# A change to a kernel

A Trainium2 kernel in raw Bass for eight cores. Each change is traced through the code before it is run; then its result is given, and at the end why.

## The inputs

From the reference program:

~~~python
kernel_name = 'mk_seq_postln_d1_jaxref_1024_1702a1'
def setup_inputs(seed: int = 0):
    np.random.seed(seed)
    _w = jnp.asarray
    def _L0_attn_setup():
        import jax, jax.numpy as jnp
        import numpy as np
        NUM_HEADS = 16
        key = jax.random.key(seed)
        ks = jax.random.split(key, 5)
        B, L, D = (2, 2048, 1024)
        x = jax.random.normal(ks[0], (B, L, D), dtype=jnp.float32)
        s = 1.0 / np.sqrt(D)
        Wqkv_w = jax.random.normal(ks[1], (3 * D, D), dtype=jnp.float32) * s
        Wqkv_b = jax.random.normal(ks[2], (3 * D,), dtype=jnp.float32) * 0.01
        out_w = jax.random.normal(ks[3], (D, D), dtype=jnp.float32) * s
        out_b = jax.random.normal(ks[4], (D,), dtype=jnp.float32) * 0.01
        return {'x': x, 'Wqkv_w': Wqkv_w, 'Wqkv_b': Wqkv_b, 'out_w': out_w, 'out_b': out_b}
    _L0_attn_in = _L0_attn_setup()
    def _L0_ffn_setup():
        import jax, jax.numpy as jnp
        import numpy as np
        DIM = 1024
        HIDDEN = 3072
        SCALE = 1.0 / 127.0
        def _dequant(w_int, dtype):
            return w_int.astype(dtype) * jnp.asarray(SCALE, dtype)
        key = jax.random.key(seed)
        k_x, k_g, k_u, k_d = jax.random.split(key, 4)
        x = jax.random.normal(k_x, (4, 2048, DIM), dtype=jnp.float32)
        w_gate = jax.random.randint(k_g, (HIDDEN, DIM), -127, 128, dtype=jnp.int32)
        w_up = jax.random.randint(k_u, (HIDDEN, DIM), -127, 128, dtype=jnp.int32)
        w_down = jax.random.randint(k_d, (DIM, HIDDEN), -127, 128, dtype=jnp.int32)
        return {'x': x, 'w_gate': w_gate, 'w_up': w_up, 'w_down': w_down}
    _L0_ffn_in = _L0_ffn_setup()
    _d = {
        "L0_attn_x": _L0_attn_in["x"],
        "L0_attn_Wqkv_w": _L0_attn_in["Wqkv_w"],
        "L0_attn_Wqkv_b": _L0_attn_in["Wqkv_b"],
        "L0_attn_out_w": _L0_attn_in["out_w"],
        "L0_attn_out_b": _L0_attn_in["out_b"],
        "L0_ffn_w_gate": _L0_ffn_in["w_gate"],
        "L0_ffn_w_up": _L0_ffn_in["w_up"],
        "L0_ffn_w_down": _L0_ffn_in["w_down"],
    }
    _x0 = _d["L0_attn_x"]
    _d["L0_attn_x"] = jax.random.normal(jax.random.fold_in(jax.random.key(seed), 1), (16, 2048, 1024), dtype=_x0.dtype)
    del _x0
    return _d
~~~

## The kernel

This version passes the check below.

~~~python
import contextlib
import numpy as np
import concourse.bass as bass
import concourse.mybir as mybir
from concourse.bass_utils import run_bass_kernel_spmd
F32 = mybir.dt.float32
BF16 = mybir.dt.bfloat16
I32 = mybir.dt.int32
AF = mybir.ActivationFunctionType
ALU = mybir.AluOpType
P = 128
D = 1024
DC = D // P
H3 = 3072
H3C = H3 // P
HEADS = 16
L = 2048
SEQS = 2
CHUNKS = SEQS * L // P
TILES = CHUNKS // 4
SCALE_K = 0.125
SQ = 1.0 / 127.0
EPS = 1e-5
SC, YO, ST = 2, 5, 7
SEMAPHORES = (
    "const", "cols", "vb", "ob", "wo0", "wo1", "xf0", "xf1", "xr0", "xr1", "tm0", "tm1", "fm0", "fm1",
    "xs0", "xs1", "xs2", "xs3", "wqa0", "wqa1", "wqa2", "wqa3", "wqb0", "wqb1", "wqb2", "wqb3", "wv0", "wv1",
    "cv2", "cv3", "cv4", "cv5", "cvd",
    "pair0", "pair1", "pair2", "pair3", "pair4", "pair5",
    "wd0", "wd1", "wd2", "wd3", "wd4", "wd5", "wd6",
    "lf0", "lf1", "lt0", "lt1", "lt2", "lt3", "out0", "out1", "out2",
    "proj", "aev", "dev", "kscale", "sc", "mask", "y", "yev", "S", "Sev", "kz", "kl", "ktev",
    "op", "xob", "res", "sq", "mean", "var", "sqrt", "rstd", "ln", "x1y",
    "g", "u", "silu", "h", "dn", "last",
)
def at_slot(h):
    return 8 * (h // 8) + 4 * (h % 2) + (h % 8) // 2
def s_evacs(G):
    return 2 * (G - G // 16)
GROUPS = 24 * TILES
def slot_of(N):
    return (N - 18) // 6 - 1, (N - 18) % 6
def bank_of(N):
    if N < 8:
        return N
    if N < 18:
        return (N + 1) % 2
    G, k = slot_of(N)
    par = G % 2
    return 1 - par if k in (2, 4) else par
def score_bank(G):
    return 1 - bank_of(18 + 6 * G)
def by_act(N):
    return N % 24 < 16 and N % 2 == 0
def evacuated(N):
    if N >= GROUPS:
        return ("h" if N % 2 else "silu"), (N - GROUPS) // 2 + 1
    T, idx = N // 24, N % 24
    if by_act(N):
        return "aev", 8 * T + idx // 2 + 1
    return "dev", 16 * T + (idx // 2 + 1 if idx < 16 else idx - 7)
def bank_free(N):
    if N < 18:
        return evacuated({8: 1, 9: 0}.get(N, N - 2))
    G, k = slot_of(N)
    if k == 1:
        return evacuated(N - 1)
    if k == 2 and G + 1 < CHUNKS:
        return "mask", 2 * (G + 1) + 1
    return evacuated(N - 3 if k == 2 else N - 2)
def gu_bank(f, hc):
    if f == 0 and hc < 12:
        return bank_of(GROUPS + 2 * hc)
    return 4 * (f % 2) + 2 * (hc % 2)
def up_bank(f, hc):
    if f == 0 and hc < 12:
        return bank_of(GROUPS + 2 * hc + 1)
    return gu_bank(f, hc) + 1
def dn_bank(f, cc):
    side = f % 2 if cc >= 2 else 1 - f % 2
    return 4 * side + 2 * (cc % 2)
WD_LOADS = [(0, 4), (4, 8), (8, 12), (12, 16), (16, 19), (19, 21), (21, 24)]
WD_OF = [i for i, (a, b) in enumerate(WD_LOADS) for _ in range(a, b)]
def build_core_program():
    nc = bass.Bass("TRN2", target_bir_lowering=False, dynamic_dma_scratch_size=8192)
    x_h = nc.dram_tensor("x", [SEQS * L, D], F32, kind="ExternalInput").ap()
    xT_h = nc.dram_tensor("xT", [TILES, P, DC, 512], F32, kind="ExternalInput").ap()
    wqa_h = nc.dram_tensor("wqa", [4, P, 2048], F32, kind="ExternalInput").ap()
    wqb_h = nc.dram_tensor("wqb", [4, P, DC * 256], F32, kind="ExternalInput").ap()
    wv_h = nc.dram_tensor("wv", [2, P, DC * 512], F32, kind="ExternalInput").ap()
    cols_h = nc.dram_tensor("cols", [P, 16], F32, kind="ExternalInput").ap()
    vb_h = nc.dram_tensor("vb", [1, D], F32, kind="ExternalInput").ap()
    wo_h = nc.dram_tensor("wo", [2, P, DC * 512], F32, kind="ExternalInput").ap()
    ob_h = nc.dram_tensor("ob", [1, D], F32, kind="ExternalInput").ap()
    wgu_h = nc.dram_tensor("wgu", [6, P, 8192], I32, kind="ExternalInput").ap()
    wd_h = nc.dram_tensor("wd", [P, H3C * D], I32, kind="ExternalInput").ap()
    out_h = nc.dram_tensor("out", [SEQS * L, D], F32, kind="ExternalOutput").ap()
    wgu_scr = nc.dram_tensor("wgu_scr", [4, P, 8192], BF16, kind="Internal").ap()
    wd_scr = nc.dram_tensor("wd_scr", [P, H3C * D], BF16, kind="Internal").ap()
    x1t_scr = nc.dram_tensor("x1t_scr", [CHUNKS, P, D], BF16, kind="Internal").ap()
    x1y_scr = nc.dram_tensor("x1y_scr", [CHUNKS * 4, 32, 4, 256], BF16, kind="Internal").ap()
    probe = nc.alloc_sbuf_tensor("_base_probe", [P, 4], F32)
    top = [nc.lookup_mloc(probe).addr]
    def put(name, shape, dtype, offset):
        return nc.alloc_sbuf_tensor_at(name, shape, dtype, offset=offset)
    def at(name, shape, dtype):
        o = (top[0] + 63) // 64 * 64
        n = 1
        for s in shape[1:]:
            n *= s
        top[0] = o + n * mybir.dt.size(dtype)
        return put(name, shape, dtype, o), o
    wqa, base = at("wqa_bf", [P, DC, 8, P], BF16)
    wqb, _ = at("wqb_bf", [P, 4, DC, 256], BF16)
    wv, _ = at("wv_bf", [P, 2, DC, 512], BF16)
    pairs = [None, None]
    pairs += [put("wgu%d" % j, [P, 2, DC, 512], BF16, base + 16384 * (j - 2)) for j in (2, 3, 4)]
    pairs[0], _ = at("wgu0", [P, 2, DC, 512], BF16)
    pairs[1], _ = at("wgu1", [P, 2, DC, 512], BF16)
    wo, base = at("wo_bf", [P, 2, DC, 512], BF16)
    pairs.append(put("wgu5", [P, 2, DC, 512], BF16, base))
    qk0, h_base = at("qk0", [P, 16, 512], BF16)
    v0, _ = at("v0", [P, 4, D], BF16)
    h_fm = put("h_fm", [P, H3C, 512], BF16, h_base)
    v1, wd_base = at("v1", [P, 4, D], BF16)
    qk1, _ = at("qk1", [P, 16, 512], BF16)
    at_sb, _ = at("at_sb", [P, HEADS, P], BF16)
    k_tm, _ = at("k_tm", [P, D], BF16)
    kz, _ = at("kz", [P, D], BF16)
    kl, _ = at("kl", [P, 2, 4, 256], BF16)
    y_fm, _ = at("y_fm", [P, DC, P], BF16)
    x1y, _ = at("x1y", [P, 2, D], BF16)
    S_sb, _ = at("S_sb", [P, DC, P], BF16)
    vb_bc, _ = at("vb_bc", [P, D], BF16)
    ob_bc, _ = at("ob_bc", [P, D], BF16)
    top[0] = wd_base + H3C * D * 2
    wd = put("wd_bf", [P, H3C, D], BF16, wd_base)
    qk, v = (qk0, qk1), (v0, v1)
    x_fm, base = at("x_fm", [P, 2, DC, 512], BF16)
    x1_fm = put("x1_fm", [P, 2, 16, DC, 32], BF16, base)
    h1f, _ = at("h1f", [P, 3, D], F32)
    xr, base = at("xr", [P, 2, D], F32)
    x1_in = put("x1_in", [P, 4, D], BF16, base)
    x1_tm, _ = at("x1_tm", [P, 2, D], BF16)
    silu_s, _ = at("silu_s", [P, 2, 512], BF16)
    sqs, _ = at("sqs", [P, D], BF16)
    mask, _ = at("mask", [P, P], BF16)
    cols, _ = at("cols_sb", [P, 16], F32)
    ones, _ = at("ones", [1, P], BF16)
    zeros, _ = at("zeros", [1, 512], BF16)
    eps, _ = at("eps", [P, 1], F32)
    stats, _ = at("stats", [P, 3, 8], F32)
    assert top[0] <= 229376, top[0]
    ps = nc.alloc_psum_tensor("ps", [P, 8, 512], F32)
    mask4 = mask[:].unsqueeze(1).to_broadcast([P, 4, P])
    mask12 = mask[:].unsqueeze(1).to_broadcast([P, 12, P])
    def two(b):
        return ps[:, b:b + 2, :].rearrange("p a n -> p (a n)")
    with contextlib.ExitStack() as ctx:
        sem = {n: ctx.enter_context(nc.semaphore(n)) for n in SEMAPHORES}
        block = ctx.enter_context(nc.Block())
        @block.tensor
        def _(e):
            def projection(T, idx):
                N = 24 * T + idx
                b = bank_of(N)
                if idx == 0:
                    e.wait_ge(sem["xf%d" % (T % 2)], 16 * ((T + 1) // 2))
                name, count = bank_free(N)
                e.wait_ge(sem[name], count)
                if idx < 16:
                    j = (idx - 8) // 2
                    if T == 0 and idx % 2 == 0:
                        e.wait_ge(sem["wqb%d" % j], 16)
                    for kc in range(DC):
                        w = wqa[:, kc, idx, :] if idx < 8 else wqb[:, j, kc, (idx % 2) * P:(idx % 2 + 1) * P]
                        ins = e.matmul(ps[:, b, :], w,
                                       x_fm[:, T % 2, kc, :], start=(kc == 0), stop=(kc == DC - 1))
                else:
                    n2, s = (idx - 16) // 4, idx % 4
                    if T == 0 and s == 0:
                        e.wait_ge(sem["wv%d" % n2], 16)
                    for kc in range(DC):
                        ins = e.matmul(ps[:, b, :], x_fm[:, T % 2, kc, s * P:(s + 1) * P],
                                       wv[:, n2, kc, :], start=(kc == 0), stop=(kc == DC - 1))
                ins.then_inc(sem["proj"], 1)
            def first_projections():
                for st in range(4):
                    e.wait_ge(sem["xs%d" % st], 16)
                    e.wait_ge(sem["wqa%d" % st], 16)
                    for j in range(8):
                        for kc in (2 * st, 2 * st + 1):
                            ins = e.matmul(ps[:, j, :], wqa[:, kc, j, :], x_fm[:, 0, kc, :],
                                           start=(kc == 0), stop=(kc == DC - 1))
                        if st == 3:
                            ins.then_inc(sem["proj"], 1)
            def gate(f, hc):
                n = 24 * f + hc
                b = gu_bank(f, hc)
                if hc == 0:
                    e.wait_ge(sem["lf%d" % (f % 2)], 64 * (f // 2 + 1))
                if f == 0 and hc % 4 == 0:
                    e.wait_ge(sem["pair%d" % (hc // 4)], 16)
                if f == 0 and hc < 12:
                    name, count = bank_free(GROUPS + 2 * hc)
                    e.wait_ge(sem[name], count)
                elif f == 0 and hc == 12:
                    e.wait_ge(sem["silu"], hc)
                elif f == 0 and hc == 13:
                    e.wait_ge(sem["mask"], 2 * CHUNKS)
                elif hc < 2:
                    e.wait_ge(sem["res"], CHUNKS + 4 * (f - 1) + hc + 1)
                else:
                    e.wait_ge(sem["silu"], n - 1)
                for kc in range(DC):
                    ins = e.matmul(ps[:, b, :], pairs[hc // 4][:, 0, kc, (hc % 4) * P:(hc % 4 + 1) * P],
                                   x1_fm[:, f % 2, :, kc, :], start=(kc == 0), stop=(kc == DC - 1))
                ins.then_inc(sem["g"], 1)
            def up(f, hc):
                n = 24 * f + hc
                b = up_bank(f, hc)
                if f == 0 and hc < 12:
                    name, count = bank_free(GROUPS + 2 * hc + 1)
                    e.wait_ge(sem[name], count)
                elif f == 0 and hc == 12:
                    e.wait_ge(sem["h"], hc)
                elif hc >= 2 and not (f == 0 and hc == 13):
                    e.wait_ge(sem["h"], n - 1)
                for kc in range(DC):
                    ins = e.matmul(ps[:, b, :], pairs[hc // 4][:, 1, kc, (hc % 4) * P:(hc % 4 + 1) * P],
                                   x1_fm[:, f % 2, :, kc, :], start=(kc == 0), stop=(kc == DC - 1))
                ins.then_inc(sem["u"], 1)
            def fill(G, k):
                T, idx = G // 4, 6 * (G % 4) + k
                if T < TILES - 1:
                    projection(T + 1, idx)
                elif idx % 2 == 0:
                    gate(0, idx // 2)
                else:
                    up(0, idx // 2)
            def scores(G):
                T, c = G // 4, G % 4
                if c == 0:
                    for N in (24 * T + 14, 24 * T + 15):
                        name, count = evacuated(N)
                        e.wait_ge(sem[name], count)
                name, count = evacuated(17 + 6 * G)
                e.wait_ge(sem[name], count)
                if G > 0:
                    e.wait_ge(sem["mask"], 2 * G)
                for h in range(HEADS):
                    r0, q = 64 * (h % 2), (h % 8) // 2
                    b = SC + 2 * (h // 8) + h % 2 - 1 if h > 7 or h % 2 else score_bank(G)
                    ins = e.matmul(ps[:, b, q * P:(q + 1) * P],
                                   qk[T % 2][r0:r0 + 64, 8 + h // 2, c * P:(c + 1) * P],
                                   qk[T % 2][r0:r0 + 64, h // 2, c * P:(c + 1) * P],
                                   start=(q == 0), stop=(q == 3), skip_group_check=True)
                    if h % 8 == 7:
                        ins.then_inc(sem["sc"], 1)
            def attend(G):
                T, c, g = G // 4, G % 4, G % 16
                if G > 0:
                    e.wait_ge(sem["res"], G)
                if g > 0:
                    e.wait_ge(sem["Sev"], s_evacs(G))
                    for pair in range(DC):
                        e.matmul(ps[:, YO + pair // 4, (pair % 4) * P:(pair % 4 + 1) * P],
                                 S_sb[:, pair, :], qk[T % 2][:, pair, c * P:(c + 1) * P],
                                 start=(pair % 4 == 0), stop=False, skip_group_check=True)
                e.wait_ge(sem["mask"], 2 * G + 2)
                name, count = evacuated(24 * T + 20 + c)
                e.wait_ge(sem[name], count)
                for h in range(HEADS):
                    r0, pair = 64 * (h % 2), h // 2
                    ins = e.matmul(ps[r0:r0 + 64, YO + pair // 4, (pair % 4) * P:(pair % 4 + 1) * P],
                                   v[T % 2][:, c, h * 64:(h + 1) * 64], at_sb[:, at_slot(h), :],
                                   start=(g == 0 and pair % 4 == 0), stop=True, skip_group_check=True)
                ins.then_inc(sem["y"], 1)
            def update_state(G):
                T, c, g = G // 4, G % 4, G % 16
                if g == 15:
                    return
                e.wait_ge(sem["ktev"], G + 1)
                if g == 0:
                    if G > 0:
                        e.wait_ge(sem["Sev"], s_evacs(G - 1))
                    e.matmul(ps[:, ST, :], ones[0:1, :], zeros[0:1, :], start=True, stop=True,
                             skip_group_check=True)
                for h in range(HEADS):
                    r0, pair = 64 * (h % 2), h // 2
                    ins = e.matmul(ps[r0:r0 + 64, ST, pair * 64:(pair + 1) * 64],
                                   k_tm[:, h * 64:(h + 1) * 64], v[T % 2][:, c, h * 64:(h + 1) * 64],
                                   start=False, stop=(g == 14), skip_group_check=True)
                ins.then_inc(sem["S"], 1)
            def out_projection(G):
                e.wait_ge(sem["yev"], G + 1)
                for n2 in range(2):
                    if G == 0:
                        e.wait_ge(sem["wo%d" % n2], 16)
                    for kc in range(DC):
                        ins = e.matmul(ps[:, YO + n2, :], y_fm[:, kc, :], wo[:, n2, kc, :],
                                       start=(kc == 0), stop=(kc == DC - 1))
                ins.then_inc(sem["op"], 1)
            def down(f, cc):
                b = dn_bank(f, cc)
                n = CHUNKS + 4 * f + cc
                if cc >= 2:
                    e.wait_ge(sem["h"], 24 * f + 21 + cc)
                elif f > 0:
                    e.wait_ge(sem["res"], n - 1)
                elif cc == 0:
                    e.wait_ge(sem["res"], CHUNKS)
                else:
                    e.wait_ge(sem["Sev"], s_evacs(CHUNKS - 1))
                if n == 2 * CHUNKS - 1:
                    for n2 in range(2):
                        for hc in range(H3C):
                            ins = e.matmul(ps[:, b + n2, :], h_fm[:, hc, cc * P:(cc + 1) * P],
                                           wd[:, hc, n2 * 512:(n2 + 1) * 512],
                                           start=(hc == 0), stop=(hc == H3C - 1))
                        ins.then_inc(sem["dn"], 1)
                    return
                for hc in range(H3C):
                    if cc == 0:
                        e.wait_ge(sem["h"], 24 * f + hc + 1)
                        if f == 0:
                            e.wait_ge(sem["wd%d" % WD_OF[hc]], 16)
                    for n2 in range(2):
                        ins = e.matmul(ps[:, b + n2, :], h_fm[:, hc, cc * P:(cc + 1) * P],
                                       wd[:, hc, n2 * 512:(n2 + 1) * 512],
                                       start=(hc == 0), stop=(hc == H3C - 1))
                ins.then_inc(sem["dn"], 1)
            e.wait_ge(sem["const"], 6)
            first_projections()
            for idx in range(8, 24):
                projection(0, idx)
                if idx == 18:
                    scores(0)
            for G in range(CHUNKS):
                fill(G, 0)
                attend(G)
                update_state(G)
                if G + 1 < CHUNKS:
                    scores(G + 1)
                fill(G, 1)
                fill(G, 2)
                fill(G, 3)
                out_projection(G)
                fill(G, 4)
                fill(G, 5)
            for hc in range(12, H3C):
                gate(0, hc)
                up(0, hc)
            for f in range(TILES):
                for hc in range(H3C if f else 0):
                    gate(f, hc)
                    up(f, hc)
                for cc in range(4):
                    down(f, cc)
        @block.vector
        def _(e):
            def evacuation(N):
                T, idx = N // 24, N % 24
                e.wait_ge(sem["proj"], N + 1)
                if idx < 16:
                    i = (idx + 8) % 16
                    e.tensor_scalar(qk[T % 2][:, i, :], ps[:, bank_of(N), :], SCALE_K if idx < 8 else 1.0,
                                    cols[:, i:i + 1], ALU.mult, ALU.add).then_inc(sem["dev"], 1)
                else:
                    n2, s = (idx - 16) // 4, idx % 4
                    e.tensor_tensor(v[T % 2][:, s, n2 * 512:(n2 + 1) * 512], ps[:, bank_of(N), :],
                                    vb_bc[:, n2 * 512:(n2 + 1) * 512], ALU.add).then_inc(sem["dev"], 1)
            def hidden(f, hc):
                n = 24 * f + hc
                e.wait_ge(sem["silu"], n + 1)
                e.wait_ge(sem["u"], n + 1)
                e.tensor_tensor(h_fm[:, hc, :], silu_s[:, n % 2, :], ps[:, up_bank(f, hc), :],
                                ALU.mult).then_inc(sem["h"], 1)
            def fill(G, k):
                T, idx = G // 4, 6 * (G % 4) + k
                if T < TILES - 1:
                    if not by_act(idx):
                        evacuation(24 * (T + 1) + idx)
                elif idx % 2:
                    hidden(0, idx // 2)
            def causal(G, part):
                e.wait_ge(sem["sc"], 2 * G + part + 1)
                if part == 0:
                    e.tensor_tensor(at_sb[:, 0:4, :], ps[:, score_bank(G), :].rearrange("p (b q) -> p b q", q=P),
                                    mask4, ALU.mult).then_inc(sem["mask"], 1)
                else:
                    e.tensor_tensor(at_sb[:, 4:16, :],
                                    ps[:, SC:SC + 3, :].rearrange("p a (b q) -> p (a b) q", q=P),
                                    mask12, ALU.mult).then_inc(sem["mask"], 1)
            def turn_k(t):
                T, c = t // 4, t % 4
                for N in (24 * T + 6, 24 * T + 7):
                    name, count = evacuated(N)
                    e.wait_ge(sem[name], count)
                if t > 0:
                    e.wait_ge(sem["kl"], 256 * t)
                e.transpose(kz[:].rearrange("p (j f b) -> p j f b", j=4, b=32),
                            qk[T % 2][:, 8:16, c * P:(c + 1) * P].rearrange("p f (j a) -> p j f a", a=32),
                            ).then_inc(sem["kz"], 1)
            def residual(G):
                e.wait_ge(sem["op"], G + 1)
                e.wait_ge(sem["xob"], G + 1)
                if G > 2:
                    e.wait_ge(sem["ln"], G - 2)
                e.scalar_tensor_tensor(h1f[:, G % 3, :], two(YO), 1.0, xr[:, G % 2, :], ALU.mult, ALU.add,
                                       accum_out=stats[:, G % 3, 0:1]).then_inc(sem["res"], 1)
            def residual2(f, cc):
                n = CHUNKS + 4 * f + cc
                q = 4 * f + cc
                e.wait_ge(sem["dn"], q + 1)
                e.wait_ge(sem["lt%d" % cc], 16 * (f + 1))
                if q > 2:
                    e.wait_ge(sem["out%d" % (n % 3)], 16 * (q // 3))
                else:
                    e.wait_ge(sem["ln"], n - 2)
                e.scalar_tensor_tensor(h1f[:, n % 3, :], two(dn_bank(f, cc)), SQ * SQ, x1_in[:, cc, :],
                                       ALU.mult, ALU.add,
                                       accum_out=stats[:, n % 3, 0:1]).then_inc(sem["res"], 1)
            def last_residual(half):
                n = 2 * CHUNKS - 1
                st = stats[:, n % 3, :]
                e.wait_ge(sem["dn"], 4 * TILES + half)
                if half == 0:
                    e.wait_ge(sem["lt3"], 16 * TILES)
                    e.wait_ge(sem["out%d" % (n % 3)], 16 * ((n - CHUNKS) // 3))
                c = slice(half * 512, (half + 1) * 512)
                e.scalar_tensor_tensor(h1f[:, n % 3, c], ps[:, dn_bank(TILES - 1, 3) + half, :], SQ * SQ, x1_in[:, 3, c],
                                       ALU.mult, ALU.add, accum_out=st[:, 2 * half:2 * half + 1]).then_inc(sem["res"], 1)
            def last_moments():
                n = 2 * CHUNKS - 1
                st = stats[:, n % 3, :]
                m = 2 * n
                e.wait_ge(sem["res"], n + 1)
                e.wait_ge(sem["sq"], n + 1)
                e.tensor_scalar(st[:, 4:5], st[:, 0:1], 1.0 / D, None, ALU.mult).then_inc(sem["mean"], 1)
                e.tensor_scalar(st[:, 6:7], st[:, 1:2], EPS, None, ALU.add).then_inc(sem["mean"], 1)
                last_residual(1)
                e.wait_ge(sem["res"], n + 2)
                e.wait_ge(sem["mean"], m + 2)
                e.scalar_tensor_tensor(st[:, 4:5], st[:, 2:3], 1.0 / D, st[:, 4:5],
                                       ALU.mult, ALU.add).then_inc(sem["mean"], 1)
                e.wait_ge(sem["mean"], m + 3)
                e.tensor_scalar_mul(st[:, 3:4], st[:, 4:5], -1.0).then_inc(sem["mean"], 1)
                e.wait_ge(sem["mean"], m + 4)
                e.scalar_tensor_tensor(st[:, 6:7], st[:, 4:5], st[:, 3:4], st[:, 6:7],
                                       ALU.mult, ALU.add).then_inc(sem["var"], 1)
                e.wait_ge(sem["sqrt"], n + 1)
                e.reciprocal(st[:, 7:8], st[:, 5:6]).then_inc(sem["rstd"], 1)
                e.wait_ge(sem["rstd"], n + 1)
                e.tensor_scalar(h1f[:, n % 3, 512:], h1f[:, n % 3, 512:], st[:, 3:4], st[:, 7:8],
                                ALU.add, ALU.mult).then_inc(sem["last"], 1)
            def moments(n):
                st = stats[:, n % 3, :]
                e.wait_ge(sem["res"], n + 1)
                e.tensor_scalar_mul(st[:, 2:3], st[:, 0:1], -1.0 / (D * D)).then_inc(sem["mean"], 1)
                e.tensor_scalar_mul(st[:, 3:4], st[:, 0:1], -1.0 / D).then_inc(sem["mean"], 1)
                e.wait_ge(sem["mean"], 2 * n + 2)
                e.wait_ge(sem["sq"], n + 1)
                e.scalar_tensor_tensor(st[:, 4:5], st[:, 0:1], st[:, 2:3], st[:, 1:2],
                                       ALU.mult, ALU.add).then_inc(sem["var"], 1)
            def reciprocal(n):
                e.wait_ge(sem["sqrt"], n + 1)
                e.reciprocal(stats[:, n % 3, 6:7], stats[:, n % 3, 5:6]).then_inc(sem["rstd"], 1)
            def turn_x1(G):
                e.wait_ge(sem["ln"], G + 1)
                if G > 1:
                    e.wait_ge(sem["fm%d" % (G % 2)], 16 * (G // 2))
                e.transpose(x1y[:, G % 2, :], x1_tm[:, G % 2, :]).then_inc(sem["x1y"], 1)
            e.wait_ge(sem["cols"], 16)
            e.tensor_scalar_mul(cols[:, 8:16], cols[:, 8:16], SCALE_K).then_inc(sem["kscale"], 1)
            e.wait_ge(sem["const"], 6)
            e.wait_ge(sem["kscale"], 1)
            for idx in (1, 3, 5, 7):
                evacuation(idx)
            turn_k(0)
            for idx in (9, 11, 13, 15):
                evacuation(idx)
            e.wait_ge(sem["vb"], 16)
            evacuation(16)
            evacuation(17)
            evacuation(18)
            causal(0, 0)
            evacuation(19)
            causal(0, 1)
            evacuation(20)
            turn_k(1)
            evacuation(21)
            evacuation(22)
            evacuation(23)
            for G in range(CHUNKS):
                fill(G, 0)
                if G + 1 < CHUNKS:
                    causal(G + 1, 0)
                fill(G, 1)
                if G + 1 < CHUNKS:
                    causal(G + 1, 1)
                fill(G, 2)
                fill(G, 3)
                if G + 2 < CHUNKS:
                    turn_k(G + 2)
                if G > 0:
                    turn_x1(G - 1)
                residual(G)
                fill(G, 4)
                moments(G)
                fill(G, 5)
                reciprocal(G)
            for f in range(TILES):
                for hc in range(0 if f else 12, H3C):
                    hidden(f, hc)
                    if f == 0 and hc == 13:
                        turn_x1(CHUNKS - 1)
                    if f > 0 and hc == 1:
                        reciprocal(CHUNKS + 4 * f - 1)
                for cc in range(4 if f < TILES - 1 else 3):
                    residual2(f, cc)
                    moments(CHUNKS + 4 * f + cc)
                    if cc < 3:
                        reciprocal(CHUNKS + 4 * f + cc)
            last_residual(0)
            last_moments()
        @block.scalar
        def _(e):
            def evacuation(N):
                T, idx = N // 24, N % 24
                i = (idx + 8) % 16
                e.wait_ge(sem["proj"], N + 1)
                e.activation(qk[T % 2][:, i, :], ps[:, bank_of(N), :], AF.Identity, bias=cols[:, i:i + 1],
                             scale=SCALE_K if idx < 8 else 1.0).then_inc(sem["aev"], 1)
            def silu(f, hc):
                n = 24 * f + hc
                e.wait_ge(sem["g"], n + 1)
                if n > 1:
                    e.wait_ge(sem["h"], n - 1)
                e.activation(silu_s[:, n % 2, :], ps[:, gu_bank(f, hc), :], AF.Silu,
                             scale=SQ).then_inc(sem["silu"], 1)
            def fill(G, k):
                T, idx = G // 4, 6 * (G % 4) + k
                if T < TILES - 1:
                    if by_act(idx):
                        evacuation(24 * (T + 1) + idx)
                elif idx % 2 == 0:
                    silu(0, idx // 2)
            def square(n):
                e.wait_ge(sem["res"], n + 1)
                e.activation(sqs[:], h1f[:, n % 3, :], AF.Square, scale=1.0 / 32.0,
                             accum_out=stats[:, n % 3, 1:2]).then_inc(sem["sq"], 1)
            def root(n):
                e.wait_ge(sem["var"], n + 1)
                e.activation(stats[:, n % 3, 5:6], stats[:, n % 3, 4:5], AF.Sqrt,
                             bias=eps[:]).then_inc(sem["sqrt"], 1)
            def k_tokens(G):
                e.wait_ge(sem["kl"], 256 * (G + 1))
                if G > 0:
                    e.wait_ge(sem["S"], s_evacs(G) // 2)
                e.activation(k_tm[:].rearrange("p (f i b) -> p f i b", f=DC, b=32),
                             kl[:, G % 2, :, :].rearrange("p i (f b) -> p f i b", b=32),
                             AF.Copy).then_inc(sem["ktev"], 1)
            e.wait_ge(sem["kscale"], 1)
            e.wait_ge(sem["const"], 6)
            for idx in range(0, 16, 2):
                evacuation(idx)
            k_tokens(0)
            for G in range(CHUNKS):
                fill(G, 0)
                e.wait_ge(sem["y"], G + 1)
                e.activation(y_fm[:].rearrange("p a n -> p (a n)"), two(YO), AF.Copy).then_inc(sem["yev"], 1)
                if (G + 1) % 16 > 0:
                    e.wait_ge(sem["S"], s_evacs(G + 1) // 2)
                    for r0 in (0, 64):
                        e.activation(S_sb[r0:r0 + 64, :, r0:r0 + 64],
                                     ps[r0:r0 + 64, ST, :].rearrange("p (a d) -> p a d", d=64),
                                     AF.Copy).then_inc(sem["Sev"], 1)
                fill(G, 2)
                if G + 1 < CHUNKS:
                    k_tokens(G + 1)
                fill(G, 4)
                square(G)
                root(G)
            for f in range(TILES):
                for hc in range(0 if f else 12, H3C):
                    silu(f, hc)
                    if f > 0 and hc == 1:
                        root(CHUNKS + 4 * f - 1)
                for cc in range(4 if f < TILES - 1 else 3):
                    square(CHUNKS + 4 * f + cc)
                    if cc < 3:
                        root(CHUNKS + 4 * f + cc)
            n = 2 * CHUNKS - 1
            st = stats[:, n % 3, :]
            for half in range(2):
                e.wait_ge(sem["res"], n + 1 + half)
                e.activation(sqs[:, half * 512:(half + 1) * 512], h1f[:, n % 3, half * 512:(half + 1) * 512],
                             AF.Square, scale=1.0 / 32.0,
                             accum_out=st[:, 1 + 4 * half:2 + 4 * half]).then_inc(sem["sq"], 1)
            e.wait_ge(sem["sq"], n + 2)
            e.wait_ge(sem["var"], n + 1)
            e.activation(st[:, 5:6], st[:, 5:6], AF.Sqrt, bias=st[:, 6:7]).then_inc(sem["sqrt"], 1)
            e.wait_ge(sem["last"], 1)
            e.dma_start(out=out_h[(CHUNKS - 1) * P:, 512:], in_=h1f[:, n % 3, 512:]).then_inc(sem["last"], 16)
            e.wait_ge(sem["last"], 17)
        @block.gpsimd
        def _(e):
            def load_x_fm(T):
                if T > 1:
                    e.wait_ge(sem["proj"], 24 * (T - 1))
                e.dma_start(out=x_fm[:, T % 2, :, :], in_=xT_h[T],
                            max_dma_last_dim=8192).then_inc(sem["xf%d" % (T % 2)], 16)
            def convert(k):
                if k < 16:
                    c = slice((k % 4) * 2048, (k % 4 + 1) * 2048)
                    e.dma_start(out=wgu_scr[k // 4][:, c], in_=wgu_h[2 + k // 4][:, c],
                                max_dma_last_dim=8192).then_inc(sem["cv%d" % (2 + k // 4)], 16)
                elif k < 28:
                    c = slice((k - 16) * 2048, (k - 15) * 2048)
                    e.dma_start(out=wd_scr[:, c], in_=wd_h[:, c],
                                max_dma_last_dim=8192).then_inc(sem["cvd"], 16)
            def add_bias(G):
                e.wait_ge(sem["xr%d" % (G % 2)], 16 * (G // 2 + 1))
                e.tensor_tensor(xr[:, G % 2, :], xr[:, G % 2, :], ob_bc[:], ALU.add).then_inc(sem["xob"], 1)
            def normalise(n, dest):
                st = stats[:, n % 3, :]
                e.wait_ge(sem["rstd"], n + 1)
                e.tensor_scalar(dest, h1f[:, n % 3, :], st[:, 3:4], st[:, 6:7],
                                ALU.add, ALU.mult).then_inc(sem["ln"], 1)
            for st in range(4):
                e.dma_start(out=x_fm[:, 0, 2 * st:2 * st + 2, :], in_=xT_h[0][:, 2 * st:2 * st + 2, :],
                            max_dma_last_dim=8192).then_inc(sem["xs%d" % st], 16)
                e.dma_start(out=wqa[:, 2 * st:2 * st + 2, :, :], in_=wqa_h[st],
                            max_dma_last_dim=8192).then_inc(sem["wqa%d" % st], 16)
            e.memset(mask[:], 1.0).then_inc(sem["const"], 1)
            e.wait_ge(sem["const"], 1)
            e.affine_select(out=mask[:], in_=mask[:], compare_op=ALU.is_ge, fill=0.0, base=0,
                            pattern=[[1, P]], channel_multiplier=-1).then_inc(sem["const"], 1)
            e.memset(ones[:], 1.0).then_inc(sem["const"], 1)
            e.memset(zeros[:], 0.0).then_inc(sem["const"], 1)
            e.memset(eps[:], EPS).then_inc(sem["const"], 1)
            e.memset(S_sb[:], 0.0).then_inc(sem["const"], 1)
            for j in range(4):
                e.dma_start(out=wqb[:, j, :, :], in_=wqb_h[j],
                            max_dma_last_dim=8192).then_inc(sem["wqb%d" % j], 16)
            e.dma_start(out=vb_bc[:], in_=vb_h.partition_broadcast(P)).then_inc(sem["vb"], 16)
            for n2 in range(2):
                e.dma_start(out=wv[:, n2, :, :], in_=wv_h[n2],
                            max_dma_last_dim=8192).then_inc(sem["wv%d" % n2], 16)
            load_x_fm(1)
            e.dma_start(out=ob_bc[:], in_=ob_h.partition_broadcast(P)).then_inc(sem["ob"], 16)
            for n2 in range(2):
                e.dma_start(out=wo[:, n2, :, :], in_=wo_h[n2],
                            max_dma_last_dim=8192).then_inc(sem["wo%d" % n2], 16)
            e.wait_ge(sem["ob"], 16)
            add_bias(0)
            for G in range(CHUNKS):
                T = G // 4
                if G + 1 < CHUNKS:
                    add_bias(G + 1)
                if G % 4 == 0 and T + 2 < TILES:
                    load_x_fm(T + 2)
                if G in (1, 2):
                    e.dma_start(out=pairs[G - 1][:].rearrange("p a b c -> p (a b c)"), in_=wgu_h[G - 1],
                                max_dma_last_dim=8192).then_inc(sem["pair%d" % (G - 1)], 16)
                if G >= 3:
                    convert(2 * (G - 3))
                    convert(2 * (G - 3) + 1)
                if G > 1:
                    e.wait_ge(sem["tm%d" % (G % 2)], 16 * (G // 2))
                    e.wait_ge(sem["x1y"], G - 1)
                normalise(G, x1_tm[:, G % 2, :])
            for n in range(CHUNKS, 2 * CHUNKS - 1):
                normalise(n, h1f[:, n % 3, :])
            n = 2 * CHUNKS - 1
            st = stats[:, n % 3, :]
            e.wait_ge(sem["rstd"], n + 1)
            e.tensor_scalar(h1f[:, n % 3, :512], h1f[:, n % 3, :512], st[:, 3:4], st[:, 7:8],
                            ALU.add, ALU.mult).then_inc(sem["ln"], 1)
        @block.sync
        def _(e):
            def load_xr(G):
                if G > 1:
                    e.wait_ge(sem["res"], G - 1)
                e.dma_start(out=xr[:, G % 2, :], in_=x_h[G * P:(G + 1) * P, :]).then_inc(sem["xr%d" % (G % 2)], 16)
            def move_k(t):
                e.wait_ge(sem["kz"], t + 1)
                if t > 1:
                    e.wait_ge(sem["ktev"], t - 1)
                for i in range(4):
                    for j in range(4):
                        e.dma_start(out=kl[32 * j:32 * j + 32, t % 2, i, :],
                                    in_=kz[32 * i:32 * i + 32, 256 * j:256 * j + 256]).then_inc(sem["kl"], 16)
            def store_x1(G):
                e.wait_ge(sem["ln"], G + 1)
                e.dma_start(out=x1t_scr[G], in_=x1_tm[:, G % 2, :]).then_inc(sem["tm%d" % (G % 2)], 16)
            def store_x1y(G):
                e.wait_ge(sem["x1y"], G + 1)
                e.dma_start(out=x1y_scr[4 * G:4 * G + 4].rearrange("i b j n -> (i b) (j n)"),
                            in_=x1y[:, G % 2, :]).then_inc(sem["fm%d" % (G % 2)], 16)
            def load_x1f(f):
                e.wait_ge(sem["fm0"], 16 * (2 * f + 2))
                e.wait_ge(sem["fm1"], 16 * (2 * f + 2))
                if f < 2:
                    e.wait_ge(sem["proj"], 24 * (TILES - 1 + f))
                else:
                    e.wait_ge(sem["u"], 24 * (f - 1))
                for j in range(4):
                    e.dma_start(out=x1_fm[32 * j:32 * j + 32, f % 2, :, :, :].rearrange("p c k a -> p c (k a)"),
                                in_=x1y_scr[16 * f:16 * f + 16, :, j, :].rearrange("c b n -> b c n"),
                                ).then_inc(sem["lf%d" % (f % 2)], 16)
            def load_x1(f, cc):
                n = CHUNKS + 4 * f + cc
                e.wait_ge(sem["tm%d" % (cc % 2)], 16 * (2 * f + cc // 2 + 1))
                if f > 0:
                    e.wait_ge(sem["res"], n - 3)
                e.dma_start(out=x1_in[:, cc, :], in_=x1t_scr[4 * f + cc]).then_inc(sem["lt%d" % cc], 16)
            def load_pair(j):
                e.wait_ge(sem["cv%d" % j], 64)
                e.dma_start(out=pairs[j][:].rearrange("p a b c -> p (a b c)"),
                            in_=wgu_scr[j - 2]).then_inc(sem["pair%d" % j], 16)
            def load_wd(i):
                a, b = WD_LOADS[i]
                e.dma_start(out=wd[:, a:b, :].rearrange("p a n -> p (a n)"),
                            in_=wd_scr[:, a * D:b * D]).then_inc(sem["wd%d" % i], 16)
            def store_out(q):
                n = CHUNKS + q
                e.wait_ge(sem["ln"], n + 1)
                c = slice(0, 512) if q == CHUNKS - 1 else slice(0, D)
                e.dma_start(out=out_h[q * P:(q + 1) * P, c], in_=h1f[:, n % 3, c]).then_inc(sem["out%d" % (n % 3)], 16)
            e.dma_start(out=cols[:], in_=cols_h).then_inc(sem["cols"], 16)
            move_k(0)
            e.wait_ge(sem["wv1"], 16)
            load_xr(0)
            move_k(1)
            load_xr(1)
            for G in range(CHUNKS):
                if G == CHUNKS - 6:
                    load_x1f(0)
                if G == CHUNKS - 4:
                    e.wait_ge(sem["proj"], 24 * TILES)
                    load_pair(2)
                    load_pair(3)
                    load_pair(4)
                    load_x1f(1)
                if G + 2 < CHUNKS:
                    move_k(G + 2)
                if G > 0:
                    store_x1y(G - 1)
                if G + 2 < CHUNKS:
                    load_xr(G + 2)
                store_x1(G)
            e.wait_ge(sem["ktev"], CHUNKS)
            e.wait_ge(sem["op"], CHUNKS)
            e.wait_ge(sem["xob"], CHUNKS)
            load_pair(5)
            e.wait_ge(sem["cvd"], 16 * 12)
            for i in (6, 0, 1, 2, 3, 4):
                load_wd(i)
            e.wait_ge(sem["res"], CHUNKS)
            for cc in range(4):
                load_x1(0, cc)
            store_x1y(CHUNKS - 1)
            e.wait_ge(sem["fm0"], 16 * CHUNKS // 2)
            e.wait_ge(sem["fm1"], 16 * CHUNKS // 2)
            load_wd(5)
            for f in range(TILES):
                if f > 0 and f + 1 < TILES:
                    load_x1f(f + 1)
                for cc in range(4):
                    if f + 1 < TILES:
                        load_x1(f + 1, cc)
                    store_out(4 * f + cc)
            e.wait_ge(sem["out0"], 16 * 11)
            e.wait_ge(sem["out1"], 16 * 10)
            e.wait_ge(sem["out2"], 16 * 11)
    return nc
_NC_CACHE = {}
def kernel(L0_attn_x, L0_attn_Wqkv_w, L0_attn_Wqkv_b, L0_attn_out_w,
           L0_attn_out_b, L0_ffn_w_gate, L0_ffn_w_up, L0_ffn_w_down):
    x = np.ascontiguousarray(np.asarray(L0_attn_x, dtype=np.float32))
    wqkv = np.asarray(L0_attn_Wqkv_w, np.float32)
    bias = np.asarray(L0_attn_Wqkv_b, np.float32)
    wqa = np.ascontiguousarray(wqkv[D:2 * D].reshape(8, P, 4, 2, P).transpose(2, 4, 3, 0, 1)).reshape(4, P, 2048)
    wqb = np.ascontiguousarray(wqkv[:D].reshape(4, 256, DC, P).transpose(0, 3, 2, 1)).reshape(4, P, DC * 256)
    wv = np.ascontiguousarray(wqkv[2 * D:].reshape(2, 512, DC, P).transpose(0, 3, 2, 1)).reshape(2, P, DC * 512)
    cols = np.ascontiguousarray(bias[:2 * D].reshape(16, P).T)
    vb = np.ascontiguousarray(bias[2 * D:].reshape(1, D))
    wo = np.ascontiguousarray(np.asarray(L0_attn_out_w, np.float32).reshape(2, 512, DC, P)
                              .transpose(0, 3, 2, 1)).reshape(2, P, DC * 512)
    ob = np.ascontiguousarray(np.asarray(L0_attn_out_b, np.float32).reshape(1, D))
    gu = np.stack([np.asarray(L0_ffn_w_gate, np.int32), np.asarray(L0_ffn_w_up, np.int32)])
    wgu = np.ascontiguousarray(gu.reshape(2, 6, 512, 4, DC, 32).transpose(1, 3, 5, 0, 4, 2)).reshape(6, P, 8192)
    wd = np.ascontiguousarray(np.asarray(L0_ffn_w_down, np.int32).reshape(D, H3C, P)
                              .transpose(2, 1, 0)).reshape(P, H3C * D)
    if "nc" not in _NC_CACHE:
        _NC_CACHE["nc"] = build_core_program()
    nc = _NC_CACHE["nc"]
    in_maps = []
    for core in range(8):
        xc = x[2 * core:2 * core + 2].reshape(SEQS * L, D)
        xT = np.ascontiguousarray(xc.reshape(TILES, 512, DC, P).transpose(0, 3, 2, 1))
        in_maps.append({
            "x": np.ascontiguousarray(xc), "xT": xT, "wqa": wqa, "wqb": wqb, "wv": wv, "cols": cols, "vb": vb,
            "wo": wo, "ob": ob, "wgu": wgu, "wd": wd,
        })
    res = run_bass_kernel_spmd(nc, in_maps, core_ids=list(range(8)))
    return np.concatenate([r["out"].reshape(SEQS, L, D) for r in res.results], axis=0)
~~~

## The check

Each version is built for the chip and then run in the instruction-level simulator with its race detector on. The run must end, and the outputs must be finite and agree with the reference within bounds. A version can fail by a data race, a semaphore race, a deadlock, NaN or inf, wrong values, a read of memory that it has not written, or a refusal by the build. The simulator fills memory that was never written with NaN and refuses most reads of bytes that still belong to an earlier tile. The race detector takes semaphore waits and drains, with what follows from them, as order. Queue order serves between TensorE's matmuls and transposes, except in the row-tile case below; on another engine it does not order a compute instruction's write after an earlier compute instruction's read, whatever the distance. It also counts as data races, when nothing orders them, two engines on one PSUM bank and 32-partition quadrant, reads included; two matmuls from different row tiles of one tiling mode into one bank and quadrant; and two Pool instructions in which different Q7 cores both read or both write the same 16 partitions, the cores being counted from each operand's start partition. A wait on an engine's compute instruction covers its earlier compute instructions. Most reads of SBUF or PSUM bytes last written under another tensor's name are refused, padding included.

## Change 1, to the kernel above

~~~diff
--- before.py
+++ after.py
@@ -29,7 +29,7 @@
     "pair0", "pair1", "pair2", "pair3", "pair4", "pair5",
     "wd0", "wd1", "wd2", "wd3", "wd4", "wd5", "wd6",
     "lf0", "lf1", "lt0", "lt1", "lt2", "lt3", "out0", "out1", "out2",
-    "proj", "aev", "dev", "kscale", "sc", "mask", "y", "yev", "S", "Sev", "kz", "kl", "ktev",
+    "proj", "aev", "dev", "kscale", "sc", "mask", "y", "yev", "S", "Sev", "kT", "ktev",
     "op", "xob", "res", "sq", "mean", "var", "sqrt", "rstd", "ln", "x1y",
     "g", "u", "silu", "h", "dn", "last",
 )
@@ -126,13 +126,11 @@
     qk1, _ = at("qk1", [P, 16, 512], BF16)
     at_sb, _ = at("at_sb", [P, HEADS, P], BF16)
     k_tm, _ = at("k_tm", [P, D], BF16)
-    kz, _ = at("kz", [P, D], BF16)
-    kl, _ = at("kl", [P, 2, 4, 256], BF16)
     y_fm, _ = at("y_fm", [P, DC, P], BF16)
-    x1y, _ = at("x1y", [P, 2, D], BF16)
     S_sb, _ = at("S_sb", [P, DC, P], BF16)
     vb_bc, _ = at("vb_bc", [P, D], BF16)
     ob_bc, _ = at("ob_bc", [P, D], BF16)
+    x1y, _ = at("x1y", [P, 2, D], BF16)
     top[0] = wd_base + H3C * D * 2
     wd = put("wd_bf", [P, H3C, D], BF16, wd_base)
     qk, v = (qk0, qk1), (v0, v1)
@@ -144,6 +142,7 @@
     x1_tm, _ = at("x1_tm", [P, 2, D], BF16)
     silu_s, _ = at("silu_s", [P, 2, 512], BF16)
     sqs, _ = at("sqs", [P, D], BF16)
+    ident, _ = at("ident", [P, P], BF16)
     mask, _ = at("mask", [P, P], BF16)
     cols, _ = at("cols_sb", [P, 16], F32)
     ones, _ = at("ones", [1, P], BF16)
@@ -152,6 +151,7 @@
     stats, _ = at("stats", [P, 3, 8], F32)
     assert top[0] <= 229376, top[0]
     ps = nc.alloc_psum_tensor("ps", [P, 8, 512], F32)
+    tr = ps[:, YO, :].bitcast(BF16)
     mask4 = mask[:].unsqueeze(1).to_broadcast([P, 4, P])
     mask12 = mask[:].unsqueeze(1).to_broadcast([P, 12, P])
     def two(b):
@@ -261,6 +261,8 @@
                 T, c, g = G // 4, G % 4, G % 16
                 if G > 0:
                     e.wait_ge(sem["res"], G)
+                else:
+                    e.wait_ge(sem["ktev"], 1)
                 if g > 0:
                     e.wait_ge(sem["Sev"], s_evacs(G))
                     for pair in range(DC):
@@ -294,6 +296,7 @@
                 ins.then_inc(sem["S"], 1)
             def out_projection(G):
                 e.wait_ge(sem["yev"], G + 1)
+                e.wait_ge(sem["ktev"], min(G + 2, CHUNKS))
                 for n2 in range(2):
                     if G == 0:
                         e.wait_ge(sem["wo%d" % n2], 16)
@@ -301,6 +304,16 @@
                         ins = e.matmul(ps[:, YO + n2, :], y_fm[:, kc, :], wo[:, n2, kc, :],
                                        start=(kc == 0), stop=(kc == DC - 1))
                 ins.then_inc(sem["op"], 1)
+            def k_transposes(G):
+                T, c = G // 4, G % 4
+                for N in (24 * T + 6, 24 * T + 7):
+                    name, count = evacuated(N)
+                    e.wait_ge(sem[name], count)
+                if G > 0:
+                    e.wait_ge(sem["yev"], G)
+                for fc in range(DC):
+                    ins = e.transpose(tr[:, fc * P:(fc + 1) * P], qk[T % 2][:, 8 + fc, c * P:(c + 1) * P], ident[:])
+                ins.then_inc(sem["kT"], 1)
             def down(f, cc):
                 b = dn_bank(f, cc)
                 n = CHUNKS + 4 * f + cc
@@ -330,12 +343,14 @@
                                        wd[:, hc, n2 * 512:(n2 + 1) * 512],
                                        start=(hc == 0), stop=(hc == H3C - 1))
                 ins.then_inc(sem["dn"], 1)
-            e.wait_ge(sem["const"], 6)
+            e.wait_ge(sem["const"], 8)
             first_projections()
             for idx in range(8, 24):
                 projection(0, idx)
                 if idx == 18:
                     scores(0)
+                if idx == 20:
+                    k_transposes(0)
             for G in range(CHUNKS):
                 fill(G, 0)
                 attend(G)
@@ -344,6 +359,8 @@
                     scores(G + 1)
                 fill(G, 1)
                 fill(G, 2)
+                if G + 1 < CHUNKS:
+                    k_transposes(G + 1)
                 fill(G, 3)
                 out_projection(G)
                 fill(G, 4)
@@ -392,16 +409,6 @@
                     e.tensor_tensor(at_sb[:, 4:16, :],
                                     ps[:, SC:SC + 3, :].rearrange("p a (b q) -> p (a b) q", q=P),
                                     mask12, ALU.mult).then_inc(sem["mask"], 1)
-            def turn_k(t):
-                T, c = t // 4, t % 4
-                for N in (24 * T + 6, 24 * T + 7):
-                    name, count = evacuated(N)
-                    e.wait_ge(sem[name], count)
-                if t > 0:
-                    e.wait_ge(sem["kl"], 256 * t)
-                e.transpose(kz[:].rearrange("p (j f b) -> p j f b", j=4, b=32),
-                            qk[T % 2][:, 8:16, c * P:(c + 1) * P].rearrange("p f (j a) -> p j f a", a=32),
-                            ).then_inc(sem["kz"], 1)
             def residual(G):
                 e.wait_ge(sem["op"], G + 1)
                 e.wait_ge(sem["xob"], G + 1)
@@ -473,11 +480,10 @@
                 e.transpose(x1y[:, G % 2, :], x1_tm[:, G % 2, :]).then_inc(sem["x1y"], 1)
             e.wait_ge(sem["cols"], 16)
             e.tensor_scalar_mul(cols[:, 8:16], cols[:, 8:16], SCALE_K).then_inc(sem["kscale"], 1)
-            e.wait_ge(sem["const"], 6)
+            e.wait_ge(sem["const"], 8)
             e.wait_ge(sem["kscale"], 1)
             for idx in (1, 3, 5, 7):
                 evacuation(idx)
-            turn_k(0)
             for idx in (9, 11, 13, 15):
                 evacuation(idx)
             e.wait_ge(sem["vb"], 16)
@@ -488,7 +494,6 @@
             evacuation(19)
             causal(0, 1)
             evacuation(20)
-            turn_k(1)
             evacuation(21)
             evacuation(22)
             evacuation(23)
@@ -501,8 +506,6 @@
                     causal(G + 1, 1)
                 fill(G, 2)
                 fill(G, 3)
-                if G + 2 < CHUNKS:
-                    turn_k(G + 2)
                 if G > 0:
                     turn_x1(G - 1)
                 residual(G)
@@ -555,14 +558,12 @@
                 e.activation(stats[:, n % 3, 5:6], stats[:, n % 3, 4:5], AF.Sqrt,
                              bias=eps[:]).then_inc(sem["sqrt"], 1)
             def k_tokens(G):
-                e.wait_ge(sem["kl"], 256 * (G + 1))
+                e.wait_ge(sem["kT"], G + 1)
                 if G > 0:
                     e.wait_ge(sem["S"], s_evacs(G) // 2)
-                e.activation(k_tm[:].rearrange("p (f i b) -> p f i b", f=DC, b=32),
-                             kl[:, G % 2, :, :].rearrange("p i (f b) -> p f i b", b=32),
-                             AF.Copy).then_inc(sem["ktev"], 1)
+                e.activation(k_tm[:], tr, AF.Copy).then_inc(sem["ktev"], 1)
             e.wait_ge(sem["kscale"], 1)
-            e.wait_ge(sem["const"], 6)
+            e.wait_ge(sem["const"], 8)
             for idx in range(0, 16, 2):
                 evacuation(idx)
             k_tokens(0)
@@ -633,8 +634,12 @@
                             max_dma_last_dim=8192).then_inc(sem["xs%d" % st], 16)
                 e.dma_start(out=wqa[:, 2 * st:2 * st + 2, :, :], in_=wqa_h[st],
                             max_dma_last_dim=8192).then_inc(sem["wqa%d" % st], 16)
+            e.memset(ident[:], 0.0).then_inc(sem["const"], 1)
+            e.wait_ge(sem["const"], 1)
+            e.affine_select(out=ident[:], in_=ident[:], compare_op=ALU.not_equal, fill=1.0, base=0,
+                            pattern=[[-1, P]], channel_multiplier=1).then_inc(sem["const"], 1)
             e.memset(mask[:], 1.0).then_inc(sem["const"], 1)
-            e.wait_ge(sem["const"], 1)
+            e.wait_ge(sem["const"], 3)
             e.affine_select(out=mask[:], in_=mask[:], compare_op=ALU.is_ge, fill=0.0, base=0,
                             pattern=[[1, P]], channel_multiplier=-1).then_inc(sem["const"], 1)
             e.memset(ones[:], 1.0).then_inc(sem["const"], 1)
@@ -684,14 +689,6 @@
                 if G > 1:
                     e.wait_ge(sem["res"], G - 1)
                 e.dma_start(out=xr[:, G % 2, :], in_=x_h[G * P:(G + 1) * P, :]).then_inc(sem["xr%d" % (G % 2)], 16)
-            def move_k(t):
-                e.wait_ge(sem["kz"], t + 1)
-                if t > 1:
-                    e.wait_ge(sem["ktev"], t - 1)
-                for i in range(4):
-                    for j in range(4):
-                        e.dma_start(out=kl[32 * j:32 * j + 32, t % 2, i, :],
-                                    in_=kz[32 * i:32 * i + 32, 256 * j:256 * j + 256]).then_inc(sem["kl"], 16)
             def store_x1(G):
                 e.wait_ge(sem["ln"], G + 1)
                 e.dma_start(out=x1t_scr[G], in_=x1_tm[:, G % 2, :]).then_inc(sem["tm%d" % (G % 2)], 16)
@@ -730,10 +727,8 @@
                 c = slice(0, 512) if q == CHUNKS - 1 else slice(0, D)
                 e.dma_start(out=out_h[q * P:(q + 1) * P, c], in_=h1f[:, n % 3, c]).then_inc(sem["out%d" % (n % 3)], 16)
             e.dma_start(out=cols[:], in_=cols_h).then_inc(sem["cols"], 16)
-            move_k(0)
             e.wait_ge(sem["wv1"], 16)
             load_xr(0)
-            move_k(1)
             load_xr(1)
             for G in range(CHUNKS):
                 if G == CHUNKS - 6:
@@ -744,8 +739,6 @@
                     load_pair(3)
                     load_pair(4)
                     load_x1f(1)
-                if G + 2 < CHUNKS:
-                    move_k(G + 2)
                 if G > 0:
                     store_x1y(G - 1)
                 if G + 2 < CHUNKS:
~~~

### Trace

1. The diff in order.
 - Semaphores: `kz`, `kl` go; `kT` comes.
 - SBUF: `kz` and `kl` leave; `x1y` moves behind `ob_bc`; `ident` [P,128] BF16 is added.
 - `tr` is a BF16 view of PSUM bank 5 (`YO`).
 - `attend(0)` waits `ktev` 1; `out_projection(G)` waits `ktev` min(G+2, 32).
 - New PE `k_transposes`: once after projection 20, then between `fill(G, 2)` and `fill(G, 3)`.
 - `const` waits become 8.
 - DVE `turn_k` and the sync engine's `move_k` are removed.
 - `k_tokens` reads `tr`.
 - Pool builds `ident` first; the mask wait becomes 3.

2. The overlay under `wd`, in rows of 2048 bytes: v1 0–3, qk1 4–11, at_sb 12–13, k_tm 14, y_fm 15, S_sb 16, vb_bc 17, ob_bc 18, x1y 19–20, nothing in 21–23. The old layout also put `x1y` at byte 38912, rows 19–20. `WD_LOADS[5]` is (19, 21), loaded last after the full `fm0`/`fm1` counts, so `x1y` is still protected.

3. Do the earlier loads hit a live tensor in rows 0–18? They follow `ktev` 32, `op` 32 and `xob` 32.
 - `op` 32 comes after every `attend`, `update_state` and `k_transposes` on PE, which covers v1, qk1, at_sb, k_tm reads and S_sb.
 - y_fm is read by the out projection itself.
 - vb_bc readers: `attend(31)` waited `evacuated(24*7+23)`, the last dev count.
 - ob_bc: `xob` 32. The k_tm write by `k_tokens(31)`: `ktev` 32.

 Load 6 now lands on unowned rows. No overlap is open.

4. Space: the `wd` span is unchanged, so growth is 256 bytes. The tensors reach 219104 bytes above the probe base against 229376, leaving 10272 for the base. With the requested 8192 of scratch about 2 KiB remains, less any small builder reserve the lines do not show.

5. Constants: Pool increments are ident memset 1, ident select 2, mask memset 3, mask select 4, ones 5, zeros 6, eps 7, S_sb 8. The ident select waits 1, when only one increment exists. The mask select waits 3, which needs all three issued. Consumers wait 8, the exact total. The select value is p − j; where it equals 0 the fill 1.0 goes in, else 0.0 is kept: an identity, complete before PE reads it.

6. Legality of the transpose. The input `qk[...][:, 8+fc, 128 tokens]` is BF16, as are `ident` and the output; the Trainium skill's PSUM page says a transpose writes the input dtype uncast. Eight outputs of 256 bytes fill exactly 2048 bytes, one bank. The same page warns that 2-byte transposes go in aligned pairs; runs of 128 at offsets of 256 bytes satisfy that. ScalarE may read BF16 from PSUM at element alignment. `tr[:, fc*128+j]` is feature fc*128+j per token, matching the old `(f i b)` order, so `k_tm` holds the same values.

7. First trip: is bank 5 free for `k_transposes(0)`? N=5 used it; later projections use banks 0 and 1, and `scores(0)` uses 2, 3, 4 and a bank of 0/1. `evacuated(7)` gives dev 4, and DVE evacuates 1, 3, 5, 7, so 5 is done. `evacuated(6)` gives aev 4. All eight k features are thus written. Then `k_tokens(0)` waits `kT` 1, and `attend(0)` writes bank 5 only after `ktev` 1.

8. Can that start-up stall? ACT sits in `k_tokens(0)` until projection 20 has issued. Projections 16 to 23 wait on DVE counts: N=18 on evacuation 16, N=19 on 18, N=20 on mask 1, N=21 on 19, and so on. The DVE list has `evacuation(18)`, then `causal(0, 0)`, then 19. None needs ACT beyond its first eight evacuations, so PE reaches `k_transposes(0)`.

9. Middle trip G=3. `attend(3)` waits `res` 3; ACT copies y and gives `yev` 4. `k_transposes(4)` waits `evacuated(30)` and `(31)`, projected in G=1 fills, and `yev` 4, so overwriting bank 5 after y is safe. `k_tokens(4)` follows ACT `fill(3, 2)`, whose projection PE issued before the transposes, and waits `S` 4 from `update_state(3)`, also earlier. `out_projection(3)` waits `ktev` 5, then writes banks 5 and 6. No circular wait; DVE `residual(3)` reads after `op` 4.

10. Do the transposes disturb accumulation? The PSUM page says such a transpose clears the bank's bits and never accumulates. At that point y is finished and copied, and the out projection begins with `start`. The next `attend` starts its own group per bank. The open S group lives in bank 7, untouched.

11. Boundary and last trips. At G=15 `update_state` returns without `S`; `k_tokens(16)` waits 16−1=15, reached at G=14, the last reader of k_tm before it. `k_transposes(31)` issues at G=30 on qk1. At G=31 there is no transpose and `out_projection` waits min(33, 32)=32, already given by `k_tokens(31)`. In the last tile PE fills are gate/up on banks 0/1, and the silu in `fill(G, 2)` has its gate issued before the transposes.

12. Lost waits: did anything lean on `turn_k` or `move_k`? Overwriting qk by tile T+2 waits `proj`, and PE issued tile T's transposes earlier; the TensorE page says matmuls complete in program order. `h_fm` over qk0 waits `u` and `silu`, later than `k_transposes(27)` and all ACT writes. Sync's remaining loads and stores have their own `res`, `proj`, `fm` and `ln` waits. DVE's at_sb writes wait `sc`, issued after the previous `attend`. Each closes on its own line.

13. Weighing. The riskiest new access is PE writing `tr` in bank 5 between ACT's y copy and the out projection; `e.wait_ge(sem["yev"], G)` before it and `e.wait_ge(sem["ktev"], min(G + 2, CHUNKS))` after it close both sides, and `attend(0)` has its own wait. What stays unproven is builder acceptance of the bitcast view and the exact base address. The forecast is a pass.

Verdict before the run: it passes the check (chance of passing: 88 in 100).

### Result

The version passed the check. It also gave the right result on a Trainium2 chip.

## Why change 1 passed

A near version failed with a data race:

~~~text
PsumBankConflict: PSUM bank conflict (core 0): PE WRITE(ps) and the earlier Activation READ(ps) both use PSUM bank 5, partitions 0-31, and nothing orders them: the earlier instruction is Activation instruction #9 and engine PE is only synchronized with Activation instructions through #8.
Prior Instruction I-11831 : ACT Activation out=[dt.bfloat16@k_tm_59_set:[[1024, 128], [1, 1024]]] in=[dt.bfloat16@ps_set+5120:[[8192, 128], [1, 1024]], 0, 1, 0] func=ActivationFunctionType.Copy  update:S[ktev]++1
[cut]
~~~

From that version to this one:

~~~diff
--- before.py
+++ after.py
@@ -127,10 +127,9 @@
     at_sb, _ = at("at_sb", [P, HEADS, P], BF16)
     k_tm, _ = at("k_tm", [P, D], BF16)
-    ident, _ = at("ident", [P, P], BF16)
     y_fm, _ = at("y_fm", [P, DC, P], BF16)
-    x1y, _ = at("x1y", [P, 2, D], BF16)
     S_sb, _ = at("S_sb", [P, DC, P], BF16)
     vb_bc, _ = at("vb_bc", [P, D], BF16)
     ob_bc, _ = at("ob_bc", [P, D], BF16)
+    x1y, _ = at("x1y", [P, 2, D], BF16)
     top[0] = wd_base + H3C * D * 2
     wd = put("wd_bf", [P, H3C, D], BF16, wd_base)
@@ -144,4 +143,5 @@
     silu_s, _ = at("silu_s", [P, 2, 512], BF16)
     sqs, _ = at("sqs", [P, D], BF16)
+    ident, _ = at("ident", [P, P], BF16)
     mask, _ = at("mask", [P, P], BF16)
     cols, _ = at("cols_sb", [P, 16], F32)
@@ -262,4 +262,6 @@
                 if G > 0:
                     e.wait_ge(sem["res"], G)
+                else:
+                    e.wait_ge(sem["ktev"], 1)
                 if g > 0:
                     e.wait_ge(sem["Sev"], s_evacs(G))
~~~

The change moves the k transposes to TensorE and stages them in `tr`, which is PSUM bank 5 (`YO`). That bank is also written by `attend` and `out_projection`, while ScalarE reads `tr` in `k_tokens`. The weakest place is the first chunk.

For G > 0, `out_projection(G-1)` waits `ktev` G+1 on the same queue, so PE has already waited for `k_tokens(G)` when `attend(G)` writes bank 5. For G = 0 no out projection comes first, and `e.wait_ge(sem["res"], G)` is skipped. With g = 0, `attend(0)` goes straight to the y matmuls into bank 5, after `mask` 2 and a dev count, neither of which follows from ACT's copy. Only `e.wait_ge(sem["ktev"], 1)` in the new `else` orders it.

The near version lacks that `else`. Its message names PE WRITE(ps) against Activation instruction #9 on bank 5, which increments `ktev`. ACT issues eight evacuations and then `k_tokens(0)`, so #9 is `k_tokens(0)`. PE was synchronized through #8, the last of those evacuations. The PE instruction is not printed, but the code leaves only a y matmul of `attend(0)`: every later PE write of bank 5 comes after a wait for `yev` 1, which ACT gives after #9. The other lines that differ move `ident` and `x1y` in SBUF and change no wait and no PSUM access.

The rule, one engine at a time on a bank and quadrant, stands in the PSUM skill page and the check.

The trace in hindsight. The deciding step is 7: "`attend(0)` writes bank 5 only after `ktev` 1", with step 9 closing the later chunks.

Step 7 says "`evacuated(7)` gives dev 4, and DVE evacuates 1, 3, 5, 7, so 5 is done", which recounts correctly. Step 5's count of 8 and step 4's 219104 bytes recount too. Step 11's `S` 15 and `ktev` 32 hold.

Step 8 is false in one detail: it says that projections 16 to 23 wait on DVE counts, but N=16 waits `evacuated(14)`, which is `aev` 8, an ACT count. That is the last of ACT's first eight evacuations, so the step's conclusion that PE reaches `k_transposes(0)` stands. In step 9, ACT's `fill(3, 2)` is empty, since index 20 is evacuated by DVE; `k_tokens(4)` has nothing to wait for there.

Step 4 left a possible builder reserve and the base address unprinted, and step 13 left acceptance of the bitcast view open. The pass settles that the build takes both, and the chip result shows the transposed values right there.

To carry over. When a steady loop protects a shared PSUM bank through a wait in the previous trip, check the first trip by itself: a new ScalarE read of that bank needs a wait that covers it before TensorE's next write there.
